# A change to a kernel

A Trainium2 kernel in raw Bass. Each change is traced through the code before it is run; then its result is given, and at the end why.

## The inputs

From the reference program:

~~~python
kernel_name = 'mk_hybrid_d1_jaxref_r8_b15e29'
~~~

The reference program's inputs, by name, type and shape:

~~~text
L0_attn_a_hidden_states: float32 [4, 512, 256]
L0_attn_a_W_qkvz: float32 [256, 12288]
L0_attn_a_W_ba: float32 [256, 64]
L0_attn_a_conv_weight: float32 [8192, 4]
L0_attn_a_A_log: float32 [32]
L0_attn_a_dt_bias: float32 [32]
L0_attn_a_norm_weight: float32 [128]
L0_attn_a_W_out: float32 [4096, 256]
L0_attn_b_wq: float32 [256, 256]
L0_attn_b_bq: float32 [256]
L0_attn_b_wk: float32 [256, 256]
L0_attn_b_bk: float32 [256]
L0_attn_b_wv: float32 [256, 256]
L0_attn_b_bv: float32 [256]
L0_attn_b_wo: float32 [256, 256]
L0_attn_b_bo: float32 [256]
L0_ffn_gate_w: float32 [64, 256]
L0_ffn_gu_w: float32 [64, 128, 256]
L0_ffn_dp_w: float32 [64, 256, 64]
L0_ffn_sh_gate_w: float32 [64, 256]
L0_ffn_sh_up_w: float32 [64, 256]
L0_ffn_sh_down_w: float32 [256, 64]
L0_ffn_sh_gate1_w: float32 [1, 256]
~~~

## The kernel

This version passes the check below. Parts that the changes do not touch are left out, as marked.

~~~python
import concourse.bass as bass
from concourse import mybir
from contextlib import ExitStack
F32 = mybir.dt.float32
F32R = mybir.dt.float32r
F16 = mybir.dt.float16
BF16 = mybir.dt.bfloat16
ALU = mybir.AluOpType
ACT = mybir.ActivationFunctionType
AX = mybir.AxisListType
P = 128
BATCH, SEQ, HID = 4, 512, 256
CHUNKS = SEQ // P
TILES = BATCH * CHUNKS
KT = HID // P
LN_EPS = 1e-5
NUM_K, RATIO, D = 16, 2, 128
NUM_V = NUM_K * RATIO
UNITS = BATCH * RATIO
HALVES = 2
HU = UNITS // HALVES
HB = BATCH // HALVES
TAPS = 4
BLKS = 2 + RATIO
# ... lines 25 to 30 stand in the diff
EXPERTS, INTER, TOPK = 64, 64, 8
PAIRS = EXPERTS // 2
GPAIRS = 4
GROUPS = PAIRS // GPAIRS
TB = 512
# ... lines 36 to 38 left out
HSLOT = 32
# ... lines 40 to 43 left out
        self.handle, self.per = handle, per
    def at(self, k, m=None):
        return self.per * k + (self.per if m is None else m)
    def wait(self, eng, k, m=None):
        if k >= 0:
            eng.wait_ge(self.handle, self.at(k, m))
class Later(Mark):
    def at(self, k, m=None):
        return super().at(k - (k + CHUNKS - 1) // CHUNKS, m)
class Core:
    def __init__(self, nc, ctx):
        self.nc = nc
        sb = lambda name, shape, dt=F32: ctx.enter_context(nc.sbuf_tensor(name, shape, dt))
        self.x = sb("x", [P, TILES, HID])
        self.cf = sb("cf", [P, 6, P])
        self.ident = self.cf[:, 0, :]
        self.incl = self.cf[:, 1, :]
# ... lines 61 to 70 stand in the diff
    def sem(self, ctx, name):
        self.used.append(ctx.enter_context(self.nc.semaphore(name)))
        return self.used[-1]
# ... lines 74 to 80 left out
def load_inputs(nc, core, x_in, cf_in, ch_in):
    with ExitStack() as ctx:
# ... lines 83 to 86 left out
        def _(sp):
            sp.dma_start(core.x[:, :, :], x_in.rearrange("(t p) c -> p t c", p=P)).then_inc(loaded, 16)
            sp.dma_start(core.cf[:, :, :], cf_in).then_inc(loaded, 16)
            sp.dma_start(core.ch[:, :, :], ch_in).then_inc(loaded, 16)
# ... lines 91 to 97 left out
def norm_transpose(nc, tag, core, x, tiles, xh, xl, psum, beside=None):
    pairs = tiles // 2
    with ExitStack() as ctx:
        sb = lambda name, shape, dt=F32: ctx.enter_context(nc.sbuf_tensor(tag + name, shape, dt))
# ... lines 102 to 110 left out
        with nc.Block() as block:
            def lo(dve, g):
# ... lines 113 to 116 left out
            def _(dve):
# ... lines 118 to 123 left out
                for g in range(pairs):
                    if g >= 2:
                        dve.wait_ge(s_tr, g - 1)
                    for j in range(2):
                        t = 2 * g + j
                        nc.vector.tensor_scalar(xn[:, g % 2, j, :], x[:, t, :], mv[:, t, 0:1], rstd[:, t:t + 1],
                                                ALU.subtract, ALU.mult).then_inc(s_xn, 1)
# ... lines 131 to 153 left out
            def _(act):
                for g in range(pairs):
                    act.wait_ge(s_tr, g + 1)
                    nc.scalar.activation(out(xh, g), psum[g % 2][:, :].rearrange("p (t k n) -> p t k n", t=2, k=KT),
                                         ACT.Copy).then_inc(s_hi, 1)
# ... lines 159 to 172 left out
def attn_a(nc, core, w_in, wba_in, rows_in, taps_in, nw_in, wout_in):
    with ExitStack() as top:
# ... lines 175 to 177 left out
        bank = [top.enter_context(nc.psum_tensor(f"a_bank{i}", [P, 512], F32)) for i in range(8)]
# ... lines 179 to 187 left out
def factors(nc, core, xh, xl, tab, bank, wba_in, rows_in, taps_in):
    with ExitStack() as ctx:
        sb = lambda name, shape, dt=F32: ctx.enter_context(nc.sbuf_tensor("f_" + name, shape, dt))
# ... lines 191 to 195 left out
        rows = sb("rows", [P, 2, NUM_V])
# ... lines 197 to 205 left out
        with nc.Block() as block:
            @block.sync
            def _(sp):
                sp.dma_start(wb[:, :, :], wba_in).then_inc(s_ld, 16)
                sp.dma_start(rows[:, :, :], rows_in).then_inc(s_ld, 16)
# ... lines 211 to 213 left out
            def _(pe):
                pe.wait_ge(s_w, 1)
                pe.wait_ge(s_wl, 1)
                for i in range(TILES):
                    cols = slice(i * P, (i + 1) * P)
# ... lines 219 to 225 left out
            def _(act):
                act.wait_ge(s_ld, 48)
                nc.scalar.activation(wbh[:, :, :], wb[:, :, :], ACT.Copy).then_inc(s_w, 1)
                nc.scalar.activation(ea[:, :], rows[:, 0, :], ACT.Exp).then_inc(s_ea, 1)
# ... lines 230 to 242 left out
            def _(dve):
# ... lines 244 to 276 left out
                nc.vector.tensor_scalar(y, ln, -1.0, None, ALU.mult).then_inc(s_g, 1)
# ... lines 278 to 280 left out
def delta_rule(nc, core, ctx, xh, xl, tab, bank, wr, wh, wl, wor, wo, nwt, w_in, nw_in, wout_in):
    sb = lambda name, shape, dt=F32: ctx.enter_context(nc.sbuf_tensor("d_" + name, shape, dt))
    tabk = sb("tabk", [P, 2, TABW])
    kq = sb("kq", [P, RING, BATCH, 2, P])
    kt = sb("kt", [P, RING, BATCH, P])
# ... lines 286 to 297 left out
    gm = sb("gm", [P, UNITS, P])
    et = sb("et", [P, UNITS, P])
    kqm = sb("kqm", [P, BATCH, 2, P])
    bn = gm
    bh = sb("bh", [P, UNITS, P], F16)
    bl = sb("bl", [P, UNITS, P], F16)
# ... lines 304 to 309 stand in the diff
    rn = sb("rn", [P, UNITS, P])
    qs = sb("qs", [P, UNITS, P])
    d1 = sb("d1", [P, UNITS, P])
    d2 = sb("d2", [P, UNITS, P])
    oo = sb("oo", [P, UNITS, P])
    sumo = sb("sumo", [P, UNITS])
    mo = sb("mo", [P, UNITS])
    ro = sb("ro", [P, UNITS])
    gt = rn
    xbank = bank[0:2]
    ybank = bank[2:4]
    cbank = bank[4:6]
    pbank = bank[6:8]
    names = dict(
# ... lines 324 to 330 stand in the diff
    M = {k: (Later if k in ("ks_mm", "qs_mm", "s_scaled") else Mark)(sem(k), per) for k, per in names.items()}
    w_loaded = core.sem(ctx, "d_w_loaded")
    wo_loaded = core.sem(ctx, "d_wo_loaded")
    nw_loaded = core.sem(ctx, "d_nw_loaded")
    handles = [m.handle for m in M.values()] + [w_loaded, wo_loaded, nw_loaded]
    hs = lambda h: slice(HU * h, HU * h + HU)
    hb = lambda h: slice(HB * h, HB * h + HB)
    b3 = lambda b_: b_[:, :].rearrange("p (u n) -> p u n", n=P)
    b16 = lambda b_, n: b_[:, 0:n * P // 2].bitcast(F16).rearrange("p (u n) -> p u n", n=P)
    wide = lambda a, n: a.unsqueeze(2).broadcast_to([P, n, P])
    tile_of = lambda m, n: m.unsqueeze(1).broadcast_to([P, n, P])
# ... lines 342 to 348 stand in the diff
              "sum": ("sums_read", 1), "z0": ("z_ready", 1), "kt": ("kt_ready", 1), "z1": ("z_ready", 2),
              "kc": ("kc_ready", 1), "vt0": ("v_ready", 1), "vt1": ("v_ready", 2)}
    pb = lambda use: pbank[BANK_OF[use]]
    class Step:
        def __init__(self, n, k, fact=-1, weights=-1, project=-1, invert=-1, chain=-1, wo=-1):
# ... lines 354 to 361 left out
    def bank_free(eng, s, use):
        same = [u for u in USE if BANK_OF[u] == BANK_OF[use]]
# ... lines 364 to 370 left out
    def pe_stage(pe, name, s, halves):
# ... lines 372 to 387 left out
                    m = nc.tensor.matmul(pb("sum")[:, j * BATCH + b:j * BATCH + b + 1], sq[:, j, b, :], core.ones[:, 0:1],
                                         start=True, stop=True)
            m.then_inc(M["pm_mm"].handle, 1)
        elif name in ("z0", "z1"):
# ... lines 392 to 406 left out
        elif name == "kc":
            M["kt_ready"].wait(pe, s.k)
            bank_free(pe, s, name)
            for b in range(BATCH):
                m = nc.tensor.transpose(b3(pb(name))[:, b, :], kt[:, s.ring, b, :], core.ident)
            m.then_inc(M["pm_mm"].handle, 1)
        elif name in ("vt0", "vt1"):
# ... lines 414 to 416 left out
            for b in range(BATCH):
                m = nc.tensor.transpose(b3(pb(name))[:, b, :], v2[:, v, b, :], core.ident)
            m.then_inc(M["pm_mm"].handle, 1)
# ... lines 420 to 426 stand in the diff
        elif name == "KK":
# ... lines 428 to 484 stand in the diff
                                     start=False, stop=False)
                    m = nc.tensor.matmul(b3(xbank[h])[:, u, :], bl[:, HU * h + u, :], tt[:, HU * h + u, :],
                                         start=False, stop=u == HU - 1)
# ... lines 488 to 495 stand in the diff
                                         start=False, stop=u == HU - 1)
                m.then_inc(M["u_mm"].handle, 1)
        elif name == "ks" or name == "qs":
            if s.c == 0:
                return
            for h in halves:
                if name == "ks":
# ... lines 503 to 506 left out
                for j in range(HB):
                    b = HB * h + j
                    m = nc.tensor.matmul(cbank[h][:, j * 2 * P:(j + 1) * 2 * P], kq[:, s.ring, b, int(name == "qs"), :],
                                         st[:, b, :, :], start=True, stop=True)
                m.then_inc(M[name + "_mm"].handle, 1)
        elif name == "dl":
# ... lines 513 to 519 stand in the diff
                    m = nc.tensor.matmul(b3(cbank[h])[:, u, :], u1[:, s.two, HU * h + u, :], rn[:, HU * h + u, :],
                                         start=True, stop=True)
                m.then_inc(M["dl_mm"].handle, 1)
        elif name == "o":
            for h in halves:
                M["d1_ready"].wait(pe, s.k, h + 1)
                M["pt_ready"].wait(pe, s.invert, h + 1)
                for u in range(HU):
                    m = nc.tensor.matmul(b3(cbank[h])[:, u, :], pt[:, s.two, HU * h + u, :], d1[:, HU * h + u, :],
# ... lines 529 to 555 left out
    def act_stage(act, name, s, halves):
# ... lines 557 to 562 left out
        elif name in ("q0", "k0", "v00", "v10"):
# ... lines 564 to 571 left out
        elif name in ("qt", "kt_", "v0t", "v1t"):
# ... lines 573 to 580 left out
        elif name in ("sqq", "sqk"):
            j = ("sqq", "sqk").index(name)
            M["gated"].wait(act, s.k, j + 1)
            M["pm_mm"].wait(act, s.k - 1, USE["vt0"] + 1 + j)
            src = kq[:, s.ring, :, 1, :] if j == 0 else k2[:, :, :]
            nc.scalar.activation(sq[:, j, :, :], src, ACT.Square).then_inc(M["squared"].handle, 1)
        elif name in ("z0", "z1"):
# ... lines 588 to 592 left out
        elif name == "kc":
            M["pm_mm"].wait(act, s.k, USE[name] + 1)
            ring_free(act, s)
            nc.scalar.activation(kq[:, s.ring, :, 0, :], b3(pb(name)), ACT.Copy).then_inc(M["kc_ready"].handle, 1)
        elif name in ("vt0", "vt1"):
# ... lines 598 to 600 left out
            nc.scalar.activation(vt[:, s.ring, :, v, :], b3(pb(name)), ACT.Copy, scale=0.5
                                 ).then_inc(M["v_ready"].handle, 1)
        elif name == "D":
            for h in halves:
                M["d_mm"].wait(act, s.k, h + 1)
# ... lines 606 to 633 stand in the diff
            for h in halves:
                M["o_ready"].wait(act, s.k, h + 1)
                M["d2_ready"].wait(act, s.k, h + 1)
# ... lines 637 to 640 left out
        elif name == "gt":
            for h in halves:
                M["gt_mm"].wait(act, s.k, h + 1)
                nc.scalar.activation(gt[:, hs(h), :], b3(cbank[h]), ACT.Copy).then_inc(M["gt_ready"].handle, 1)
    def dve_stage(dve, name, s, halves):
# ... lines 646 to 658 left out
        elif name in ("qg", "kg", "v0g", "v1g"):
# ... lines 660 to 664 left out
            if blk == 1:
                M["pm_mm"].wait(dve, s.k - 1, USE["kt"] + 1)
                M["squared"].wait(dve, s.k - 1, 2)
            if blk >= 2:
                M["pm_mm"].wait(dve, s.k, USE["sum"] + 1)
            dst = (kq[:, s.ring, :, 1, :], k2[:, :, :], v2[:, 0, :, :], v2[:, 1, :, :])[blk]
            nc.vector.scalar_tensor_tensor(dst, th[:, blk % 2, :, :], 1.0, cv[:, blk % 2, :, :],
                                           ALU.add, ALU.mult).then_inc(M["gated"].handle, 1)
        elif name == "sum":
            M["pm_mm"].wait(dve, s.k, USE["sum"] + 1)
# ... lines 675 to 677 left out
        elif name in ("z0", "z1"):
# ... lines 679 to 681 left out
            nc.vector.scalar_tensor_tensor(zg[:, s.ring, hb(h), :].rearrange("p b n -> p (b n)"), tz[:, h, :], 1.0,
                                           pb(name)[:, :], ALU.add, ALU.mult).then_inc(M["z_ready"].handle, 1)
# ... lines 684 to 689 left out
        elif name == "KK":
            for h in halves:
                M["kk_mm"].wait(dve, s.k, h + 1)
                M["pt_ready"].wait(dve, s.k - 1, h + 1)
                nc.vector.tensor_tensor(kqm[:, hb(h), :, :].rearrange("p b j n -> p b (j n)"),
                                        ybank[h][:, :].rearrange("p (b n) -> p b n", b=HB),
                                        core.mkq.rearrange("p j n -> p (j n)").unsqueeze(1).broadcast_to([P, HB, 2 * P]),
                                        ALU.mult).then_inc(M["kqm_ready"].handle, 1)
        elif name == "B":
            for h in halves:
                M["kqm_ready"].wait(dve, s.k, h + 1)
                M["et_ready"].wait(dve, s.k, h + 1)
                M["bl_ready"].wait(dve, s.k - 1, h + 1)
                M["fact_ready"].wait(dve, s.fact)
                for u in range(HU * h, HU * h + HU):
# ... lines 705 to 728 stand in the diff
            M["fact_ready"].wait(dve, s.fact)
            for h in halves:
                if s.c == 0:
                    M["v_ready"].wait(dve, s.project, 2)
                    M["out_mm"].wait(dve, s.k - 1, h + 1)
                    m = nc.vector.tensor_scalar(rn[:, hs(h), :], vt[:, s.ring, hb(h), :, :].rearrange("p b v n -> p (b v) n"),
                                                -1.0, None, ALU.mult)
# ... lines 736 to 744 left out
        elif name == "qs":
            for h in halves:
# ... lines 747 to 751 left out
                else:
                    nc.vector.memset(qs[:, hs(h), :], 0.0).then_inc(M["qs_ready"].handle, 1)
# ... lines 754 to 792 left out
    def pool_stage(pool, name, s, halves):
# ... lines 794 to 804 left out
        elif name == "sum":
# ... lines 806 to 809 left out
            nc.gpsimd.tensor_scalar(qe[:, s.qe, :], ssq[:, 0, :], 1e-6 * P * P, 4e-6 * 1e-6 * P * P, ALU.mult, ALU.add
                                    ).then_inc(M["rk_own"].handle, 1)
            nc.gpsimd.tensor_tensor(rk[:, :], rk[:, :], core.consts[:, 0:BATCH], ALU.pow).then_inc(M["rk_ready"].handle, 1)
        elif name == "D0":
            M["fact_ready"].wait(pool, s.fact)
            for h in halves:
                M["bl_ready"].wait(pool, s.k - 1, h + 1)
                nc.gpsimd.tensor_tensor(gm[:, hs(h), :], tile_of(core.after, HU),
                                        wide(fact(s.par, s.c, LOGG, HU * h, HU * h + HU), HU), ALU.mult
                                        ).then_inc(M["gm_ready"].handle, 1)
# ... lines 820 to 832 stand in the diff
            for h in halves:
                M["kqm_ready"].wait(pool, s.k, h + 1)
                M["et_ready"].wait(pool, s.k, h + 1)
                M["o_mm"].wait(pool, s.chain, h + 1)
                for b in range(HB * h, HB * h + HB):
                    m = nc.gpsimd.tensor_tensor(pt[:, s.two, 2 * b:2 * b + 2, :], tile_of(kqm[:, b, 1, :], RATIO),
                                                et[:, 2 * b:2 * b + 2, :], ALU.mult)
# ... lines 840 to 857 left out
        elif name == "ro":
            for h in halves:
                M["o_sum"].wait(pool, s.k, h + 1)
                M["ga_ready"].wait(pool, s.k - 1, h + 1)
                guard = qe[:, s.qe, hb(h)].unsqueeze(2).broadcast_to([P, HB, RATIO])
                nc.gpsimd.tensor_tensor(mo[:, hs(h)].rearrange("p (b v) -> p b v", v=RATIO),
                                        sumo[:, hs(h)].rearrange("p (b v) -> p b v", v=RATIO), guard, ALU.add
                                        ).then_inc(M["ro_own"].handle, 1)
                M["ro_own"].wait(pool, s.k, h + 1)
# ... lines 867 to 880 stand in the diff
        for slot, run in enumerate(runs):
            extra(engine, slot)
            for strand, name in order:
                if strand in run:
                    name, _, half = name.partition(".")
                    stage(engine, name, run[strand], (int(half),) if half else range(HALVES))
    def block_of(runs, i, first=False, last=False):
        split_at = (0,) if first else (2, 6)
        splits = split_at[:1] if last else split_at
        with nc.Block() as block:
# ... lines 891 to 924 left out
            def _(act):
                def extra(act, slot):
# ... lines 927 to 936 left out
                    if slot in splits:
# ... lines 938 to 942 left out
                        nc.scalar.activation(wh[:, :, :], wr[:, :, :], ACT.Copy).then_inc(M["w_hi"].handle, 1)
                slots(act, act_stage, runs, extra, ORDER["scalar"])
            @block.gpsimd
            def _(pool):
                def row(par, at):
                    src = tab[:, at, :] if isinstance(at, int) else \
                        tab[:, bass.ds(at, 1), :].rearrange("p a n -> p (a n)")
                    nc.gpsimd.tensor_copy(tabk[:, par, :], src).then_inc(M["fact_ready"].handle, 1)
# ... lines 951 to 956 stand in the diff
                        for m in ("ga_ready", "d2_ready", "s_scaled", "qs_ready"):
                            M[m].wait(pool, CHUNKS - 1)
# ... lines 959 to 970 left out
    S = STEPS_A_BODY
# ... lines 972 to 979 left out
        runs = []
# ... lines 981 to 987 left out
        block_of(runs, i, last=last)
# ... lines 989 to 992 left out
def ffn(nc, core, tag, router_in, gu_in, dp_in, sgu_in, sd_in, sel_in):
    with ExitStack() as top:
        tag = tag + "_"
        sb = lambda name, shape, dt=F32: top.enter_context(nc.sbuf_tensor(tag + name, shape, dt))
        bank = [top.enter_context(nc.psum_tensor(f"{tag}bank{i}", [P, 512], F32)) for i in range(8)]
# ... lines 998 to 1003 left out
def route(nc, core, tag, xh, xl, wt, bank, router_in, sgu_in, sd_in, ahead):
    load_ahead, hi_ahead, lo_ahead = ahead
    with ExitStack() as ctx:
        sb = lambda name, shape, dt=F32: ctx.enter_context(nc.sbuf_tensor(tag + name, shape, dt))
# ... lines 1008 to 1024 left out
        ld, s_hi, s_lo, s_lg, s_ev, s_v, s_a, s_tr = (sem(n) for n in ("ld", "hi", "lo", "lg", "ev", "v", "a", "tr"))
# ... lines 1026 to 1029 left out
        with nc.Block() as block:
# ... lines 1031 to 1038 left out
            def _(act):
                act.wait_ge(ld, 48)
                for hi, raw in ((rwh[:, :, :], rw[:, :, :]), (swh[:, :, :, :], sw[:, :, :, :]), (dwh[:, :], dw[:, :])):
                    nc.scalar.activation(hi, raw, ACT.Copy).then_inc(s_hi, 1)
# ... lines 1043 to 1050 left out
                def high(t):
# ... lines 1052 to 1054 left out
                    nc.scalar.activation(ih[:, t % 2, :], a2[:, t % 2, :], ACT.Copy).then_inc(s_ih, 1)
# ... lines 1056 to 1064 left out
                for j in range(2):
                    act.wait_ge(s_tr, j + 1)
                    half = slice(j * 8 * P, (j + 1) * 8 * P)
                    nc.scalar.activation(wt[:, half], bank[6 + j][:, :].bitcast(F16), ACT.Copy).then_inc(s_te, 1)
# ... lines 1069 to 1079 left out
            def _(pe):
                pe.wait_ge(s_lo, 3)
                for i in range(TILES):
                    cols = slice(i * P, (i + 1) * P)
# ... lines 1084 to 1087 left out
                def up(t):
                    cols = slice(t * TB, (t + 1) * TB)
# ... lines 1090 to 1095 left out
                def down(t):
                    pe.wait_ge(s_il, t + 1)
                    pe.wait_ge(s_ev, 3)
                    for j in range(2):
                        if t:
                            pe.wait_ge(s_add, 4 * (t - 1) + 2 * j + 2)
                        for r in range(2):
                            cols = slice((2 * j + r) * P, (2 * j + r + 1) * P)
# ... lines 1104 to 1118 left out
            def _(dve):
                for j, (lo, raw, hi) in enumerate(((rwl[:, :, :], rw[:, :, :], rwh[:, :, :]),
# ... lines 1121 to 1123 left out
                    nc.vector.tensor_tensor(lo, raw, hi.bitcast(F32), ALU.subtract).then_inc(s_lo, 1)
# ... lines 1125 to 1129 left out
                def gate(t):
                    dve.wait_ge(s_th, t + 1)
                    nc.vector.scalar_tensor_tensor(a1[:, t % 2, :], th[:, t % 2, :], 1.0, bank[t % 2][:, :],
                                                   ALU.add, ALU.mult).then_inc(s_a1, 1)
# ... lines 1134 to 1162 left out
                nc.vector.tensor_scalar(sg[:, :], sg[:, :], 0.25, 0.25, ALU.mult, ALU.add).then_inc(s_sc, 1)
# ... lines 1164 to 1182 left out
def experts(nc, core, tag, xh, xl, wt, bank, gu_in, dp_in, sel_in, before):
    with ExitStack() as ctx:
        sb = lambda name, shape, dt=F32: ctx.enter_context(nc.sbuf_tensor(tag + name, shape, dt))
# ... lines 1186 to 1193 left out
        names = dict(g_mm=UN, u_mm=UN, w_mm=UN, th=UN, a1=UN, a2=UN, a3=UN, ih=UN, il=UN, dn=UN, added=2 * TBLOCKS,
                     hi=2, lo=2)
        M = {k: Mark(core.sem(ctx, tag + "e_" + k), per) for k, per in names.items()}
# ... lines 1197 to 1208 left out
        def split_hi(act, buf):
            nc.scalar.activation(guh[:, buf], gur[:, :, :, :], ACT.Copy).then_inc(M["hi"].handle, 1)
            nc.scalar.activation(dph[:, buf], dpr[:, :, :], ACT.Copy).then_inc(M["hi"].handle, 1)
        def split_lo(pool, buf, k):
            M["hi"].wait(pool, k)
            nc.gpsimd.tensor_tensor(gul[:, buf], gur[:, :, :, :], guh[:, buf].bitcast(F32), ALU.subtract
                                    ).then_inc(M["lo"].handle, 1)
            nc.gpsimd.tensor_tensor(dpl[:, buf], dpr[:, :, :], dph[:, buf].bitcast(F32), ALU.subtract
                                    ).then_inc(M["lo"].handle, 1)
        def load_first(sp):
            load(sp, 0)
            load_sel(sp, 0, 0)
            M["lo"].wait(sp, 0)
# ... lines 1222 to 1229 left out
        def groups(i, last=False):
            with nc.Block() as block:
                @block.sync
                def _(sp):
                    load_sel(sp, 2 * i + 1, 1)
                    if not last:
                        M["lo"].wait(sp, 0)
# ... lines 1237 to 1239 left out
                        M["lo"].wait(sp, 1)
# ... lines 1241 to 1248 left out
                def high(act, r, m):
# ... lines 1250 to 1252 left out
                    nc.scalar.activation(ih[:, g, :], a3[:, m % 2, :], ACT.Copy).then_inc(M["ih"].handle, 1)
# ... lines 1254 to 1283 left out
                def down(pe, r, m):
# ... lines 1285 to 1290 left out
                    for j in range(TB // P):
                        cols = slice(j * P, (j + 1) * P)
# ... lines 1293 to 1300 left out
                def _(pe):
                    for r in range(2):
                        if r == 1:
                            M["lo"].wait(pe, 0)
                            pe.wait_ge(ld_sel[1], 16)
                        for m in range(UN):
                            tb, pr = divmod(m, GPAIRS)
                            cols = slice(tb * TB, (tb + 1) * TB)
# ... lines 1309 to 1328 left out
                def _(dve):
                    for r in range(2):
                        for m in range(UN):
# ... lines 1332 to 1335 left out
                            nc.vector.scalar_tensor_tensor(a1[:, m % 2, :], th[:, m % 2, :], 1.0, bank[m % 2][:, :],
                                                           ALU.add, ALU.mult).then_inc(M["a1"].handle, 1)
                            M["u_mm"].wait(dve, r, m + 1)
# ... lines 1339 to 1352 left out
def attn_b(nc, core, wqk_in, bqk_in, wv_in, wo_in, brow_in, causal_in, sel_in):
    with ExitStack() as ctx:
        sb = lambda name, shape, dt=F32: ctx.enter_context(nc.sbuf_tensor("b_" + name, shape, dt))
        sem = lambda name: core.sem(ctx, "b_" + name)
        sbank = ctx.enter_context(nc.psum_tensor("b_sbank", [P, 2, 512], F32))
        tbank = ctx.enter_context(nc.psum_tensor("b_tbank", [P, 2, 512], F32))
        obank, pbank, mbank, ybank = (ctx.enter_context(nc.psum_tensor("b_" + n, [P, 512], F32))
# ... lines 1360 to 1384 left out
        ld, s_hi, s_lo = sem("ld"), sem("hi"), sem("lo")
# ... lines 1386 to 1390 left out
        def split_hi(act):
            act.wait_ge(ld, 112)
            nc.scalar.activation(wqh[:, :, :], wr[:, :, :], ACT.Copy).then_inc(s_hi, 1)
            nc.scalar.activation(wvh[:, :, :], vr[:, :, :], ACT.Copy).then_inc(s_hi, 1)
            nc.scalar.activation(bqk[:, 0:NGRP], bqk[:, 0:NGRP], ACT.Copy, scale=SCALE).then_inc(s_hi, 1)
# ... lines 1396 to 1409 left out
        S = {name: sem("s_" + name) for name in names}
        rows = lambda h: slice(HSLOT * h, HSLOT * (h + 1))
# ... lines 1412 to 1414 left out
        with nc.Block() as block:
            @block.tensor
            def _(pe):
# ... lines 1418 to 1509 left out
                for s in range(SLOTS):
# ... lines 1511 to 1516 left out
                    for i in range(ITER):
                        a = scores(s - 1, i) if 1 <= s < UNITS_B + 1 else []
                        d = turned(s - 2, i) if 2 <= s < UNITS_B + 2 else []
                        for j in range(PAIR):
# ... lines 1521 to 1524 left out
                            if d:
                                m = nc.tensor.matmul(*d[j], start=True, stop=True)
                                if j == PAIR - 1:
                                    m.then_inc(S["t_mm"], 1)
# ... lines 1529 to 1549 left out
            def _(act):
                for s in range(SLOTS):
                    for i in range(ITER):
# ... lines 1553 to 1559 left out
                        if 2 <= s < UNITS_B + 2:
                            n, c, p = s - 2, i // 2, 1 - i % 2
                            act.wait_ge(S["t_mm"], ITER * n + i + 1)
# ... lines 1563 to 1566 left out
                        if i == 0 and s < UNITS_B:
                            act.wait_ge(S["k_mm"], s + 1)
                            if s >= R3:
                                act.wait_ge(S["t_mm"], ITER * (s - R3 + 1))
                            nc.scalar.activation(k[:, s % R3, :], pbank[:, :], ACT.Identity,
                                                 bias=bqk[:, NGRP + g:NGRP + g + 1]).then_inc(S["k_ev"], 1)
                        if i == 2 and 3 <= s < UNITS_B + 3:
# ... lines 1574 to 1577 left out
                            nc.scalar.activation(raw[:, n % 2, :], obank[:, :], ACT.Copy).then_inc(S["o_ev"], 1)
            @block.gpsimd
            def _(pool):
# ... lines 1581 to 1584 left out
                def widen(n):
# ... lines 1586 to 1588 left out
                    nc.gpsimd.tensor_copy(rw[:, n % 2, :, :, :].rearrange("p t h s -> p (t h) s"),
                                          rs[:, n % 2, :, :].rearrange("p t h -> p (t h)").unsqueeze(2)
                                          .broadcast_to([P, CHUNKS * QGRP, HSLOT])).then_inc(S["wide"], 1)
# ... lines 1592 to 1602 left out
            def _(dve):
# ... lines 1604 to 1609 left out
                for s in range(SLOTS):
                    if 2 <= s < UNITS_B + 2:
                        n = s - 2
                        dve.wait_ge(S["n_mm"], n + 1)
                        if n >= 2:
                            dve.wait_ge(S["t_mm"], ITER * (n - 1))
# ... lines 1616 to 1669 left out
        core = Core(nc, ctx)
# ... lines 1671 to 1686 left out
def constants(np):
    i = np.arange(P)
    eye = i[:, None] == i[None]
# ... lines 1690 to 1696 stand in the diff
    rows = lambda w: np.ascontiguousarray(w.reshape(KT, P, -1).transpose(1, 0, 2))
    a = {}
    a["x"] = g("L0_attn_a_hidden_states").reshape(BATCH * SEQ, HID)
    a["cf"], a["ch"] = constants(np)
    a["w"] = g("L0_attn_a_W_qkvz").reshape(KT, P, NUM_K, WCOLS).transpose(2, 1, 0, 3)
    wba = g("L0_attn_a_W_ba").reshape(HID, NUM_K, 2, RATIO).transpose(0, 2, 1, 3)
    a["wba"] = rows(wba.reshape(HID, 2 * NUM_V))
    a["rows"] = np.broadcast_to(np.stack([g("L0_attn_a_A_log"), g("L0_attn_a_dt_bias")])[None], (P, 2, NUM_V))
# ... lines 1705 to 1711 left out
        one = g("L0_ffn_sh_gate1_w")
# ... lines 1713 to 1752 left out
~~~

## The check

Each version is built for the chip and then run in the instruction-level simulator with its race detector on. The run must end, and the outputs must be finite and agree with the reference within bounds. A version can fail by a data race, a semaphore race, a deadlock, NaN or inf, wrong values, a read of memory that it has not written, or a refusal by the build. The simulator fills memory that was never written with NaN and refuses most reads of bytes that still belong to an earlier tile.

## Change 1, to the kernel above

~~~diff
--- before.py
+++ after.py
@@ -25,6 +25,7 @@
 WCOLS = 2 * D + 2 * RATIO * D
 RING = 2
 STEPS_A_BODY = 2 * CHUNKS
+LEAF = 32
 LOGG, NBETA, CUM, TAIL, WHOLE = range(5)
 FACT = CHUNKS * UNITS
 TABW = 5 * FACT + BLKS * TAPS
@@ -61,10 +62,11 @@
         self.after = self.cf[:, 2, :]
         self.ones = self.cf[:, 3, :]
         self.mkq = self.cf[:, 4:6, :]
-        self.ch = sb("ch", [P, 9, P], F16)
+        self.ch = sb("ch", [P, 4, P], F16)
         self.ident_h = self.ch[:, 0, :]
         self.nident_h = self.ch[:, 1, :]
-        self.merge = [self.ch[:, 2 + m, :] for m in range(7)]
+        masks = self.ch[:, 2:4, :].rearrange("p a n -> p (a n)")
+        self.merge = [masks[:, LEAF * m:LEAF * (m + 1)] for m in range(5)]
         self.ident_b = sb("ident_b", [P, P], BF16)[:, :]
         self.consts = sb("half_power", [P, 64])
         self.used = []
@@ -304,6 +306,9 @@
     tt = sb("tt", [P, UNITS, P], F16)
     ut = sb("ut", [P, UNITS, P], F16)
     pm = sb("pm", [P, UNITS, P], F16)
+    tp = sb("tp", [P, UNITS, LEAF], F16)
+    up = sb("up", [P, UNITS, LEAF], F16)
+    pp = sb("pp", [P, UNITS, LEAF], F16)
     pt = sb("pt", [P, 2, UNITS, P])
     u1 = sb("u1", [P, 2, UNITS, P])
     st = sb("st", [P, BATCH, RATIO, P])
@@ -324,7 +329,7 @@
         pm_mm=11, raw_ready=4, halo_ready=4, tap_ready=4, conv_ready=4, conv_own=8, tanh_ready=4, gated=4, squared=2, sums_read=1,
         rk_ready=1, rk_own=2, kt_ready=1, kc_ready=1, z_tanh=2, z_ready=2, v_ready=2, w_hi=1, w_lo=1, fact_ready=1, wo_ready=1,
         gm_ready=2, d_mm=2, et_ready=2, kk_mm=2, kqm_ready=2, bn_ready=2, bh_ready=2, bl_ready=2, pt_ready=2,
-        u_ready=2, tr_mm=4, t_ready=14, p_mm=14, p_ready=14, t_mm=12, u_mm=12, u_next=14,
+        seed_ready=2, tr_mm=4, t_ready=7, p_mm=8, p_ready=8, t_mm=6, u_mm=6, u_next=9, zeroed=2,
         ks_mm=2, r_ready=2, qs_mm=2, qs_ready=2, dl_mm=2, d1_ready=2, d2_ready=2, s_mm=2, s_scaled=2, s_ready=2,
         o_mm=2, o_ready=2, o_sum=2, ro_ready=2, ga_ready=2, gt_mm=2, gt_ready=2, out_mm=2, out_added=2, ro_own=2, nw_ready=1)
     sem = lambda k: core.sem(ctx, "d_" + k)
@@ -342,7 +347,13 @@
     fact = lambda par, c, which, a, b: tabk[:, par, which * FACT + c * UNITS + a:which * FACT + c * UNITS + b]
     tap = lambda par, blk, j: tabk[:, par, 5 * FACT + blk * TAPS + j:5 * FACT + blk * TAPS + j + 1]
     H = P // 2
-    LEVELS = 5
+    LEAVES = P // LEAF
+    FULL = 4
+    leaf = lambda b: slice(LEAF * b, LEAF * (b + 1))
+    b32 = lambda b_: b_[:, 0:UNITS * LEAF].rearrange("p (u n) -> p u n", n=LEAF)
+    b64 = lambda b_: b_[:, :].rearrange("p (u n) -> p u n", n=H)
+    low, high = slice(0, H), slice(H, P)
+    F_AT, N_AT, U_FULL = 6, 4, 7
     BANK_OF = {"q": 0, "k": 1, "v0": 0, "v1": 1, "sum": 0, "z0": 1, "kt": 0, "z1": 1, "kc": 0, "vt0": 1, "vt1": 0}
     USE = {n: i for i, n in enumerate(BANK_OF)}
     READER = {"q": ("raw_ready", 1), "k": ("raw_ready", 2), "v0": ("raw_ready", 3), "v1": ("raw_ready", 4),
@@ -420,7 +431,7 @@
         elif name == "D":
             for h in halves:
                 M["gm_ready"].wait(pe, s.k, h + 1)
-                M["p_ready"].wait(pe, s.k - 1, 12 + h + 1)
+                M["p_ready"].wait(pe, s.k - 1, F_AT + h + 1)
                 for u in range(HU * h, HU * h + HU):
                     m = nc.tensor.matmul(b3(xbank[h])[:, u - HU * h, :], gm[:, u, :], core.incl, start=True, stop=True)
                 m.then_inc(M["d_mm"].handle, 1)
@@ -428,57 +439,101 @@
             M["kc_ready"].wait(pe, s.project)
             M["gated"].wait(pe, s.project, 1)
             for h in halves:
-                M["u_next"].wait(pe, s.k - 1, 12 + h + 1)
+                M["u_next"].wait(pe, s.k - 1, U_FULL + h + 1)
                 for j in range(HB):
                     b = HB * h + j
                     m = nc.tensor.matmul(ybank[h][:, j * 2 * P:(j + 1) * 2 * P], kq[:, s.ring, b, 0, :],
                                          kq[:, s.ring, b, :, :], start=True, stop=True)
                 m.then_inc(M["kk_mm"].handle, 1)
-        elif name == "TR0":
-            for h in halves:
-                M["u_ready"].wait(pe, s.k, h + 1)
-                M["et_ready"].wait(pe, s.k, h + 1)
-                for u in range(HU):
-                    m = nc.tensor.transpose(b16(xbank[h], HU)[:, u, :], ut[:, HU * h + u, :], core.ident_h)
-                m.then_inc(M["tr_mm"].handle, 1)
+        elif name == "E":
+            for h in range(HALVES):
+                M["bh_ready"].wait(pe, s.k, h + 1)
+            M["et_ready"].wait(pe, s.k, 1)
+            for u in range(UNITS):
+                for b in range(LEAVES):
+                    m = nc.tensor.matmul(b32(xbank[0])[leaf(b), u, :], bh[leaf(b), u, leaf(b)], core.ident_h[leaf(b), leaf(b)],
+                                         start=True, stop=True)
+            m.then_inc(M["tr_mm"].handle, 1)
+            M["kqm_ready"].wait(pe, s.k, 1)
+            for b in range(LEAVES):
+                m = nc.tensor.matmul(b32(ybank[0])[leaf(b), :, :], core.ident_h[leaf(b), leaf(b)], bh[leaf(b), :, leaf(b)],
+                                     start=True, stop=True)
+            m.then_inc(M["tr_mm"].handle, 1)
         elif digit(name, "P"):
             lv = int(name[1:])
-            for h in halves:
-                M["t_ready"].wait(pe, s.k, 2 * lv + h + 1)
-                M["bh_ready"].wait(pe, s.k, h + 1)
-                out, lo, hi = (b3(xbank[h]), slice(0, P), slice(0, P)) if lv < LEVELS else \
-                    (b3(xbank[h])[H:P, :, 0:H], slice(0, H), slice(H, P))
-                for u in range(HU):
-                    m = nc.tensor.matmul(out[:, u, :], bh[lo, HU * h + u, hi], tt[lo, HU * h + u, lo],
-                                         start=True, stop=True)
-                m.then_inc(M["p_mm"].handle, 1)
+            if lv == 0:
+                M["seed_ready"].wait(pe, s.k, 2)
+            else:
+                M["t_ready"].wait(pe, s.k, lv)
+                M["p_ready"].wait(pe, s.k, lv)
+            if lv < FULL:
+                for u in range(UNITS):
+                    for b in range(LEAVES):
+                        m = nc.tensor.matmul(b32(xbank[0])[leaf(b), u, :], bh[leaf(b), u, leaf(b)], tp[leaf(b), u, :],
+                                             start=True, stop=True)
+            elif lv == FULL:
+                for u in range(UNITS):
+                    for b in range(0, LEAVES, 2):
+                        m = nc.tensor.matmul(b32(xbank[0])[leaf(b + 1), u, :], bh[leaf(b), u, leaf(b + 1)], tp[leaf(b), u, :],
+                                             start=True, stop=True)
+            else:
+                for u in range(UNITS):
+                    m = nc.tensor.matmul(b64(xbank[0])[high, u, :], bh[low, u, high], tt[low, u, low], start=True, stop=True)
+            m.then_inc(M["p_mm"].handle, 1)
         elif digit(name, "T"):
             lv = int(name[1:])
-            for h in halves:
-                M["p_ready"].wait(pe, s.k, 2 * lv + h + 1)
-                if lv:
-                    M["u_next"].wait(pe, s.k, 2 * (lv - 1) + h + 1)
-                out, lo, hi = (b3(xbank[h]), slice(0, P), slice(0, P)) if lv < LEVELS else \
-                    (b3(xbank[h])[H:P, :, 0:H], slice(0, H), slice(H, P))
-                for u in range(HU):
-                    m = nc.tensor.matmul(out[:, u, :], ut[hi, HU * h + u, hi], pm[hi, HU * h + u, lo],
+            M["p_ready"].wait(pe, s.k, lv + 1)
+            if lv == 0:
+                M["et_ready"].wait(pe, s.k, 2)
+            else:
+                M["t_ready"].wait(pe, s.k, lv + (lv > FULL))
+                M["u_next"].wait(pe, s.k, lv)
+            if lv < FULL:
+                for u in range(UNITS):
+                    for b in range(LEAVES):
+                        m = nc.tensor.matmul(b32(xbank[1])[leaf(b), u, :], up[leaf(b), u, :], pp[leaf(b), u, :],
+                                             start=True, stop=True)
+                m.then_inc(M["t_mm"].handle, 1)
+                for u in range(UNITS):
+                    for b in range(LEAVES):
+                        m = nc.tensor.matmul(b32(ybank[0])[leaf(b), u, :], pp[leaf(b), u, :], up[leaf(b), u, :],
+                                             start=True, stop=True)
+                m.then_inc(M["u_mm"].handle, 1)
+            elif lv == FULL:
+                for b in range(0, LEAVES, 2):
+                    nc.tensor.matmul(b64(xbank[1])[leaf(b), :, 0:LEAF], core.ident_h[leaf(b), leaf(b)], tp[leaf(b), :, :],
+                                     start=True, stop=True)
+                    for c in (b, b + 1):
+                        nc.tensor.matmul(b64(xbank[1])[leaf(c), :, LEAF:H], core.ident_h[leaf(b + 1), leaf(c)],
+                                         tp[leaf(b + 1), :, :], start=True, stop=True)
+                for u in range(UNITS):
+                    for b in range(1, LEAVES, 2):
+                        m = nc.tensor.matmul(b64(xbank[1])[leaf(b), u, 0:LEAF], up[leaf(b), u, :], pp[leaf(b), u, :],
+                                             start=True, stop=True)
+                m.then_inc(M["t_mm"].handle, 1)
+            else:
+                for u in range(UNITS):
+                    m = nc.tensor.matmul(b64(xbank[1])[high, u, :], ut[high, u, high], pm[high, u, low], start=True, stop=True)
+                m.then_inc(M["t_mm"].handle, 1)
+        elif name == "TR0":
+            M["t_ready"].wait(pe, s.k, FULL + 2)
+            M["u_next"].wait(pe, s.k, FULL)
+            for u in range(UNITS):
+                for rows in (low, high):
+                    m = nc.tensor.matmul(b64(ybank[0])[rows, u, :], tt[rows, u, rows], core.ident_h[rows, rows],
                                          start=True, stop=True)
-                m.then_inc(M["t_mm"].handle, 1)
-                if lv == LEVELS:
-                    continue
-                for u in range(HU):
-                    m = nc.tensor.matmul(b3(ybank[h])[:, u, :], pm[:, HU * h + u, :], ut[:, HU * h + u, :],
-                                         start=True, stop=True)
-                m.then_inc(M["u_mm"].handle, 1)
+            m.then_inc(M["tr_mm"].handle, 1)
         elif name == "TR1":
-            for h in halves:
-                M["t_ready"].wait(pe, s.k, 2 * (LEVELS + 1) + h + 1)
-                for u in range(HU):
-                    m = nc.tensor.transpose(b16(ybank[h], HU)[:, u, :], tt[:, HU * h + u, :], core.ident_h)
-                m.then_inc(M["tr_mm"].handle, 1)
+            M["t_ready"].wait(pe, s.k, FULL + 3)
+            M["kqm_ready"].wait(pe, s.k, 2)
+            for u in range(UNITS):
+                m = nc.tensor.matmul(b64(ybank[1])[low, u, :], tt[high, u, low], core.ident_h[high, high], start=True, stop=True)
+            m.then_inc(M["tr_mm"].handle, 1)
         elif name == "F":
             for h in halves:
                 M["bl_ready"].wait(pe, s.k, h + 1)
+                M["t_ready"].wait(pe, s.k, FULL + 3)
+                M["p_ready"].wait(pe, s.k, F_AT)
                 nc.tensor.matmul(b3(xbank[h]), core.nident_h, tt[:, hs(h), :], start=True, stop=False)
                 for u in range(HU):
                     nc.tensor.matmul(b3(xbank[h])[:, u, :], bh[:, HU * h + u, :], tt[:, HU * h + u, :],
@@ -488,8 +543,8 @@
                 m.then_inc(M["p_mm"].handle, 1)
         elif name == "N":
             for h in halves:
-                M["p_ready"].wait(pe, s.k, 12 + h + 1)
-                M["u_next"].wait(pe, s.k, 10 + h + 1)
+                M["p_ready"].wait(pe, s.k, F_AT + h + 1)
+                M["u_next"].wait(pe, s.k, U_FULL)
                 nc.tensor.matmul(b3(ybank[h]), core.ident_h, ut[:, hs(h), :], start=True, stop=False)
                 for u in range(HU):
                     m = nc.tensor.matmul(b3(ybank[h])[:, u, :], pm[:, HU * h + u, :], ut[:, HU * h + u, :],
@@ -513,7 +568,7 @@
             for h in halves:
                 M["r_ready"].wait(pe, s.k, h + 1)
                 M["qs_ready"].wait(pe, s.k, h + 1)
-                M["u_next"].wait(pe, s.invert, 12 + h + 1)
+                M["u_next"].wait(pe, s.invert, U_FULL + h + 1)
                 if s.c == 0:
                     M["out_added"].wait(pe, s.k - 1, h + 1)
                 for u in range(HU):
@@ -606,28 +661,31 @@
                 M["bn_ready"].wait(act, s.k - 1, h + 1)
                 M["pt_ready"].wait(act, s.k - 1, h + 1)
                 nc.scalar.activation(et[:, hs(h), :], b3(xbank[h]), ACT.Exp).then_inc(M["et_ready"].handle, 1)
-        elif name == "TR0":
-            for h in halves:
-                M["tr_mm"].wait(act, s.k, h + 1)
-                M["p_mm"].wait(act, s.k - 1, 12 + h + 1)
-                nc.scalar.activation(tt[:, hs(h), :], b16(xbank[h], HU), ACT.Copy).then_inc(M["t_ready"].handle, 1)
         elif digit(name, "T"):
             lv = int(name[1:])
-            for h in halves:
-                M["t_mm"].wait(act, s.k, 2 * lv + h + 1)
-                rows, cols = (slice(0, P), slice(0, P)) if lv < LEVELS else (slice(H, P), slice(0, H))
-                nc.scalar.activation(tt[rows, hs(h), cols], b3(xbank[h])[rows, :, cols], ACT.Copy
-                                     ).then_inc(M["t_ready"].handle, 1)
-                if lv < LEVELS:
-                    M["u_mm"].wait(act, s.k, 2 * lv + h + 1)
-                    nc.scalar.activation(ut[:, hs(h), :], b3(ybank[h]), ACT.Copy).then_inc(M["u_next"].handle, 1)
+            M["t_mm"].wait(act, s.k, lv + 1)
+            if lv < FULL:
+                nc.scalar.activation(tp[:, :, :], b32(xbank[1]), ACT.Copy).then_inc(M["t_ready"].handle, 1)
+                M["u_mm"].wait(act, s.k, lv + 1)
+                nc.scalar.activation(up[:, :, :], b32(ybank[0]), ACT.Copy).then_inc(M["u_next"].handle, 1)
+            elif lv == FULL:
+                M["p_mm"].wait(act, s.k - 1, F_AT + HALVES)
+                for rows in (low, high):
+                    nc.scalar.activation(tt[rows, :, rows], b64(xbank[1])[rows, :, :], ACT.Copy
+                                         ).then_inc(M["t_ready"].handle, 1)
+            else:
+                nc.scalar.activation(tt[high, :, low], b64(xbank[1])[high, :, :], ACT.Copy).then_inc(M["t_ready"].handle, 1)
+        elif name == "TR0":
+            M["tr_mm"].wait(act, s.k, 3)
+            M["u_mm"].wait(act, s.k - 1, N_AT + HALVES)
+            for rows in (high, low):
+                nc.scalar.activation(ut[rows, :, rows], b64(ybank[0])[rows, :, :], ACT.Copy).then_inc(M["u_next"].handle, 1)
         elif name == "TR1":
-            for h in halves:
-                M["tr_mm"].wait(act, s.k, 2 + h + 1)
-                nc.scalar.activation(ut[:, hs(h), :], b16(ybank[h], HU), ACT.Copy).then_inc(M["u_next"].handle, 1)
+            M["tr_mm"].wait(act, s.k, 4)
+            nc.scalar.activation(ut[low, :, high], b64(ybank[1])[low, :, :], ACT.Copy).then_inc(M["u_next"].handle, 1)
         elif name == "N":
             for h in halves:
-                M["u_mm"].wait(act, s.k, 10 + h + 1)
+                M["u_mm"].wait(act, s.k, N_AT + h + 1)
                 M["dl_mm"].wait(act, s.chain, h + 1)
                 nc.scalar.activation(u1[:, s.two, hs(h), :], b3(ybank[h]), ACT.Copy).then_inc(M["u_next"].handle, 1)
         elif name == "osq":
@@ -705,24 +763,26 @@
                     m = nc.vector.scalar_tensor_tensor(bn[:, u, :], kqm[:, u // 2, 0, :], fact(s.par, s.c, NBETA, u, u + 1),
                                                        et[:, u, :], ALU.mult, ALU.mult)
                 m.then_inc(M["bn_ready"].handle, 1)
-        elif name == "U":
-            for h in halves:
-                M["bh_ready"].wait(dve, s.k, h + 1)
-                M["u_mm"].wait(dve, s.k - 1, 10 + h + 1)
-                nc.vector.tensor_tensor(ut[:, hs(h), :], bh[:, hs(h), :], tile_of(core.merge[0], HU), ALU.mult
-                                        ).then_inc(M["u_ready"].handle, 1)
+        elif name == "S":
+            seeds = core.merge[0].unsqueeze(1).broadcast_to([P, UNITS, LEAF])
+            M["tr_mm"].wait(dve, s.k, 1)
+            nc.vector.tensor_tensor(tp[:, :, :], b32(xbank[0]), seeds, ALU.mult).then_inc(M["seed_ready"].handle, 1)
+            M["tr_mm"].wait(dve, s.k, 2)
+            nc.vector.tensor_tensor(up[:, :, :], b32(ybank[0]), seeds, ALU.mult).then_inc(M["seed_ready"].handle, 1)
         elif digit(name, "P"):
             lv = int(name[1:])
-            for h in halves:
-                M["p_mm"].wait(dve, s.k, 2 * lv + h + 1)
-                if lv < LEVELS:
-                    m = nc.vector.tensor_tensor(pm[:, hs(h), :], b3(xbank[h]), tile_of(core.merge[lv + 1], HU), ALU.mult)
-                else:
-                    m = nc.vector.tensor_copy(pm[H:P, hs(h), 0:H], b3(xbank[h])[H:P, :, 0:H])
-                m.then_inc(M["p_ready"].handle, 1)
+            M["p_mm"].wait(dve, s.k, lv + 1)
+            if lv < FULL:
+                m = nc.vector.tensor_tensor(pp[:, :, :], b32(xbank[0]),
+                                            core.merge[lv + 1].unsqueeze(1).broadcast_to([P, UNITS, LEAF]), ALU.mult)
+            elif lv == FULL:
+                m = nc.vector.tensor_copy(pp[:, :, :], b32(xbank[0]))
+            else:
+                m = nc.vector.tensor_copy(pm[high, :, low], b64(xbank[0])[high, :, :])
+            m.then_inc(M["p_ready"].handle, 1)
         elif name == "F":
             for h in halves:
-                M["p_mm"].wait(dve, s.k, 12 + h + 1)
+                M["p_mm"].wait(dve, s.k, F_AT + h + 1)
                 nc.vector.tensor_tensor(pm[:, hs(h), :], b3(xbank[h]), tile_of(core.ident, HU), ALU.add
                                         ).then_inc(M["p_ready"].handle, 1)
         elif name == "ks":
@@ -820,13 +880,13 @@
         elif name == "BH":
             for h in halves:
                 M["bn_ready"].wait(pool, s.k, h + 1)
-                M["p_mm"].wait(pool, s.k - 1, 12 + h + 1)
+                M["p_mm"].wait(pool, s.k - 1, F_AT + h + 1)
                 nc.gpsimd.tensor_tensor(bh[:, hs(h), :], bn[:, hs(h), :], tile_of(core.ident, HU), ALU.add
                                         ).then_inc(M["bh_ready"].handle, 1)
         elif name == "BL":
             for h in halves:
                 M["bh_ready"].wait(pool, s.k, h + 1)
-                M["p_mm"].wait(pool, s.k - 1, 12 + h + 1)
+                M["p_mm"].wait(pool, s.k - 1, F_AT + h + 1)
                 nc.gpsimd.tensor_tensor(bl[:, hs(h), :], bn[:, hs(h), :], bh[:, hs(h), :], ALU.subtract
                                         ).then_inc(M["bl_ready"].handle, 1)
         elif name == "PT":
@@ -867,14 +927,13 @@
                 nc.gpsimd.tensor_tensor(ro[:, hs(h)], mo[:, hs(h)], core.consts[:, 0:HU], ALU.pow
                                         ).then_inc(M["ro_ready"].handle, 1)
     ORDER = {engine: [item.split() for item in order.replace("\n", " ").split("|")] for engine, order in dict(
-        tensor="""c ks|p q|c qs.0|i D|i KK|p k|p v0|p v1|c qs.1|c dl.0|i TR0|c dl.1|i P0|c o.0|i T0|i P1.0|c o.1|
-            i P1.1|i T1.0|p sum|i T1.1|i P2.0|c s.0|i P2.1|c s.1|i T2|i P3.0|p z0|i P3.1|i T3.0|p kt|i T3.1|
-            i P4.0|c gt.0|i P4.1|c gt.1|i T4|c out.0|i P5|c out.1|i T5|p z1|p kc|i TR1|i F|p vt0|p vt1|i N""",
-        vector="""c ks|c qs.0|p qc|i KK|i B|p kc_|i U|c qs.1|p qg|c dl.0|p kg|i P0|c dl.1|c o.0|i P1.0|c o.1|i P1.1|
-            p v0c|p sum|i P2|c s|i P3.0|c ga.0|i P3.1|c ga.1|i P4|p v0g|p v1c|i P5|p z0|p kt|p v1g|p z1|i F|
-            c out""",
-        scalar="""p q|p q0|i D|p k|p k0|p qt|p kt_|i TR0|p sqq|p v0|p v00|p sqk|i T0|c osq.0|i T1|p v1|c osq.1|i T2.0|
-            p v10|i T2.1|i T3|p v0t|c gt|i T4|p z0|p v1t|i T5|p z1|i TR1|p kc|p vt0|p vt1|i N""",
+        tensor="""c ks|p q|c qs.0|i D|i KK|p k|p v0|p v1|c qs.1|c dl.0|i E|c dl.1|i P0|c o.0|i T0|c o.1|i P1|
+            p sum|i T1|c s.0|i P2|c s.1|i T2|p z0|i P3|p kt|i T3|c gt.0|i P4|c gt.1|i T4|c out.0|i P5|i TR0|
+            c out.1|i T5|p z1|p kc|i TR1|i F|p vt0|p vt1|i N""",
+        vector="""c ks|c qs.0|p qc|i KK|i B|p kc_|c qs.1|p qg|c dl.0|i S|p kg|c dl.1|i P0|c o.0|c o.1|i P1|
+            p v0c|p sum|i P2|c s|i P3|c ga|i P4|p v0g|p v1c|i P5|p z0|p kt|p v1g|p z1|i F|c out""",
+        scalar="""p q|p q0|i D|p k|p k0|p qt|p kt_|p sqq|p v0|p v00|p sqk|i T0|c osq.0|i T1|p v1|c osq.1|i T2|
+            p v10|i T3|p v0t|c gt|i T4|p z0|p v1t|i TR0|i T5|p z1|i TR1|p kc|p vt0|p vt1|i N""",
         gpsimd="""p q|i D0|p k|i BH.0|p v0|i BH.1|i BL.0|c ss|c d2.0|i BL.1|c d2.1|i PT.0|c ro.0|p v1|c ro.1|i PT.1|
             p sum""").items()}
     def slots(engine, stage, runs, extra, order):
@@ -951,6 +1010,9 @@
                 def extra(pool, slot):
                     if first and slot == 0:
                         row(0, 0)
+                        nc.gpsimd.memset(tt[:, :, :], 0.0).then_inc(M["zeroed"].handle, 1)
+                        nc.gpsimd.memset(ut[:, :, :], 0.0).then_inc(M["zeroed"].handle, 1)
+                        M["zeroed"].wait(pool, 0)
                     if not first and slot == 0:
                         row(1, 2 * i + 1)
                     if not first and not last and slot == 4:
@@ -1690,7 +1752,10 @@
     cf = np.stack([eye, i[:, None] <= i[None], i[:, None] > i[None], np.ones((P, P), bool),
                    i[None] > i[:, None], i[None] >= i[:, None]], 1).astype(np.float32)
     same = lambda s: i[:, None] // s == i[None] // s
-    ch = np.stack([1.0 * eye, -1.0 * eye] + [1.0 * (same(2 << m) & ~same(1 << m) | eye) for m in range(7)], 1)
+    masks = [1.0 * (same(2 << m) & ~same(1 << m) | eye) for m in range(5)]
+    masks = [sum(m[:, b * LEAF:(b + 1) * LEAF] for b in range(P // LEAF)) for m in masks]
+    masks = np.concatenate(masks + [np.zeros((P, 2 * P - 5 * LEAF))], 1).reshape(P, 2, P)
+    ch = np.concatenate([1.0 * eye[:, None], -1.0 * eye[:, None], masks], 1)
     return cf, ch.astype(np.float16)
 def laid_out(np, inputs):
     g = lambda k: np.asarray(inputs[k])
~~~

### Trace

1. Hunks in order, facts only.
- `LEAF = 32` is added.
- `core.ch` goes from `[P, 9, P]` to `[P, 4, P]`; `merge` becomes five `[P, 32]` column slices.
- New F16 tiles `tp`, `up`, `pp` `[P, 8, 32]`.
- Semaphore `per` values: `seed_ready=2, tr_mm=4, t_ready=7, p_mm=8, p_ready=8, t_mm=6, u_mm=6, u_next=9, zeroed=2`; `u_ready` goes.
- Views `b32`, `b64`; constants `F_AT=6, N_AT=4, U_FULL=7`.
- PE: new `E`, rewritten P, T, TR0, TR1; new wait indices in D, KK, F, N, dl.
- ACT: T, TR0, TR1, N. DVE: `U` replaced by `S`; P, F. Pool: BH, BL waits.
- `ORDER` strings; Pool memsets of `tt` and `ut`; host masks.

2. Host constants. Each mask m for 0..4 is nonzero only inside blocks of at most 32, so summing the four column blocks gives a lossless `[P, 32]`. Five give 160 columns, plus 256-160=96 zeros, reshaped to `(P, 2, P)`. With two identities `ch` is `(P, 4, P)`, matching the tile. `merge[lv + 1]` reaches index 4 at lv=3. Closed.

3. Space. `ch` loses 5·128·2=1280 bytes; the three tiles add 3·8·32·2=1536. Net +256 bytes per partition; no total can be formed. In PSUM, `b32` is 256 columns and `b64` is 512: one bank each.

4. Counts per step. `tr_mm`: E 2, TR0 1, TR1 1 = 4. `t_ready`: T0..T3 4, T4 2, T5 1 = 7. `p_mm` and `p_ready`: P0..P5 6, F 2 = 8. `t_mm`: 6. `u_mm`: 4 + N 2 = 6. `u_next`: 4 + TR0 2 + TR1 1 + N 2 = 9. All agree, and each semaphore is raised by a single engine.

5. Seed. E transposes `bh[leaf(b), u, leaf(b)]` into `b32(xbank[0])`, and copies the diagonal blocks into `b32(ybank[0])`. Are those banks free? `et_ready` 1 covers ACT's read of `xbank[0]`; `kqm_ready` 1 covers DVE's read of `ybank[0]`. Both `bh_ready` halves are awaited. S writes `tp` after `tr_mm` 1 and `up` after 2. The mask is symmetric, so `tp` is the masked transpose as before. `tp` and `up` are fully written before P0, which waits `seed_ready` 2.

6. Levels 0..3. P0 writes `xbank[0]` after S has read it; DVE writes `pp`; T0 waits `p_ready` 1 and `et_ready` 2 (frees `xbank[1]`). ACT rewrites `tp` after `t_mm` 1 and `up` after `u_mm` 1. P1 waits `t_ready` 1 and `p_ready` 1; T1 waits `u_next` 1. Could DVE overwrite `pp` while T0 still reads it? Its P1 copy waits `p_mm` 2, raised by a matmul after T0; the Trainium skill's TensorE page says matmuls start and complete in program order. Closed. T3 waits `t_ready` 3, `u_next` 3, `p_ready` 4.

7. Level 4. P4 waits `t_ready` 4 and `p_ready` 4, and writes only leaves 1 and 3 of `xbank[0]`. `tensor_copy(pp[:, :, :], b32(xbank[0]))` also reads leaves 0 and 2: unwritten? P3 wrote those bytes, and a start flag clears bits, not data. Finite, and T4 uses only odd leaves of `pp`. Closed.

8. T4 fills `b64(xbank[1])`. For b=0: leaf 0 columns 0:32 get `tp[leaf 0]`; c=0 uses `ident_h[leaf(1), leaf(0)]`, which is zero, so leaf 0 columns 32:64 get zeros; c=1 puts `tp[leaf 1]` in leaf 1 columns 32:64. The odd loop puts `up^T pp` in leaf 1 columns 0:32. All 64 columns of every leaf are written and nothing accumulates, so the repeated start flags are harmless.

9. Question: do two row tiles collide in one bank and quadrant in T4? Leaf 0 receives from row tile 0 (`tp[leaf(0)]`), then from row tile 32 (`tp[leaf(1)]`) in the next instruction, with no wait. The PSUM page says software must keep different row tiles off one bank at the same time, and that such writes in one bank × quadrant raise an error on silicon. The columns are disjoint and both are on one in-order queue, so memory order of the values is not in doubt. E and P0..P3 use different quadrants per row tile. Whether the check sees two TensorE instructions as a bank conflict is not shown by the code; this stays an open risk.

10. Into `tt`. ACT T4 waits `p_mm` 8 of k-1 (F has finished with `tt`), writes low rows then high rows. P5 needs `t_ready` 5, the low block: correct. It writes `b64(xbank[0])[high]` after `p_ready` 5; DVE copies into `pm[high, :, low]`. TR0 waits `t_ready` 6 and `u_next` 4, transposing both diagonal blocks into `ybank[0]`. ACT evacuates high first, so T5's `u_next` 5 is exactly `ut[high, :, high]`; it also waits `t_ready` 6 and `p_ready` 6. ACT writes `tt[high, :, low]`, count 7.

11. TR1 waits `t_ready` 7 and `kqm_ready` 2 (frees `ybank[1]`), giving `ut[low, :, high]`, `u_next` 7. F waits `t_ready` 7 and `p_ready` 6, which free both `xbank` banks. N waits `u_next` 7 and `p_ready` 7 or 8. D waits `p_ready` 6+h+1 of k-1, KK `u_next` 7+h+1, dl the same, BH and BL `p_mm` 6+h+1: each is the right F or N event.

12. Unwritten quarters: `tt[low, :, high]` and `ut[high, :, low]` are read by F and N and written only by the memsets. Pool does them in the first slot, waits `zeroed` 2, and only then runs its stages; D0's `gm_ready` leads through D, ACT and E to every later access. `zeroed.wait(pool, 0)` is 2, matching two increments. The later reset of handles is in lines left out.

13. Operand rules. All tiles start at 0, 32, 64 or 96 with output partition equal to column tile; M and K are 32 or 64; all F16 operands. ACT and DVE output to F16 SBUF from float32 PSUM. GpSimd touches only SBUF. Nothing illegal.

14. Deadlock. Path at E: Pool BH.1 needs `bn_ready` from DVE B, which precedes S. DVE S follows dl.0; PE dl.0 precedes E. ACT sqk needs `gated` 2 from `kg` after S, and stands before T0; S needs only E. `sum` on PE needs sqk, which precedes ACT T0, so no cycle. PE gt.1 precedes T4, and ACT gt precedes T4; gt.1 needs DVE ga, before DVE P4. ACT v1t precedes TR0 and needs `v1c`, before DVE P5. TR0 on PE precedes T5; DVE P5 precedes it too. DVE z1 before F needs ACT z1, placed after T5; PE z1 follows T5. ACT TR1 before `kc`: PE TR1 follows PE `kc`, and vt1's need for `kc` comes later. No cycle in the printed stages.

15. Values. Off-diagonal terms T22·B21·T11 appear at every level as before: masks for 2..32, then 64 and 128 explicitly. The Newton step F, N is unchanged.

16. Weighing. Counts, waits, layout and initialisation all close; the riskiest new reads, the untouched quarters of `tt` and `ut`, close at the Pool memsets with `M["zeroed"].wait(pool, 0)`. The one remaining exposure is step 9, two row tiles into one quadrant of `xbank[1]`, possible rather than certain. The forecast is a pass, with a bank conflict as the alternative.

Verdict before the run: it passes the check (chance of passing: 72 in 100).

### Result

The version failed with a data race.

~~~text
PsumBankConflict: PSUM bank conflict (core 0): PE WRITE(a_bank1) and the earlier PE WRITE(a_bank1) both use PSUM bank 1, partitions 0-31, and nothing orders them: the earlier instruction is PE instruction #700 and engine PE is only synchronized with PE instructions through #699. PSUM collision: two Tensor Engine matmuls from different row tiles (stationary operands at SBUF partitions 0 and 32, tiling mode 32x32) write the same PSUM bank quadrant (partitions 0-31 and 0-31) without ordering. The PE array runs different row tiles of one tiling mode concurrently; on trn2 this is NRT error 1004 (PSUM_COLLISION) at 4 or more fp32 columns per matmul and silently wrong sums at 1-2 columns.
Prior Instruction I-1358 :  PE Matmult wait:S[d_u_next]>=4 out=[dt.float32@a_bank1_set:[[512, 32], [64, 8], [1, 32]]] in=[dt.float16@d_tp_set:[[256, 32], [1, 256]], dt.float16@ch_set:[[512, 32], [1, 32]]] start_tensor_calc=True stop_tensor_calc=True tile_size=(32, 32) tile_position=(0, 0) 
Current Instruction I-1359 :  PE Matmult out=[dt.float32@a_bank1_set+32:[[512, 32], [64, 8], [1, 32]]] in=[dt.float16@d_tp_set+8192:[[256, 32], [1, 256]], dt.float16@ch_set+16384:[[512, 32], [1, 32]]] start_tensor_calc=True stop_tensor_calc=True tile_size=(32, 32) tile_position=(32, 0) 
~~~

## Trying a fix

Step 9 of the trace found it: I-1358 at `tile_position=(0, 0)` and I-1359 at `(32, 0)` write partitions 0-31 of `a_bank1`. The zero block must come from the row tile of its own leaf; `b=2` has the same slip, cured by the same line.

~~~diff
--- before.py
+++ after.py
@@ -505,6 +505,6 @@
                                      start=True, stop=True)
                     for c in (b, b + 1):
-                        nc.tensor.matmul(b64(xbank[1])[leaf(c), :, LEAF:H], core.ident_h[leaf(b + 1), leaf(c)],
-                                         tp[leaf(b + 1), :, :], start=True, stop=True)
+                        nc.tensor.matmul(b64(xbank[1])[leaf(c), :, LEAF:H], core.ident_h[leaf(c), leaf(b + 1)],
+                                         tp[leaf(c), :, :], start=True, stop=True)
                 for u in range(UNITS):
                     for b in range(1, LEAVES, 2):
~~~

For `c = b` the stationary block `ident_h[leaf(b), leaf(b + 1)]` is still zero, and for `c = b + 1` it is still the identity, so the values stay. Every write of T4 now has its row tile equal to its output leaf. Within any one bank quadrant, P4, P5, TR0, TR1, F and N change row tiles only behind waits on readers of the earlier writes. No count or space changes. The remaining risk is a later fault in left-out lines that the early stop hid. Chance of passing: 87 in 100.

The patched version passed the check.

The run confirms that the reported pair is gone and that the check meets no second fault; the patched version was not run on a chip. The patch cures the fault by choosing operands: it adds no wait, no matmul and no memset, and gives up no part of the change. The two even leaves were both at fault, and the one line mends both. The printed code shows no other place to mend.

## Why change 1 failed

The rule comes from the Trainium skill's PSUM page: different row tiles may not write one bank × quadrant at the same time, and software must order them. Disjoint columns do not lift it. Before the change, levels 0 to 4 used full 128-partition operands. The 64-row matmuls of level 5 came behind waits on the evacuation of the earlier writes.

A chip would be harmed: the PSUM page measured error 1004 for such writes at 4 or more fp32 columns per matmul, and each of these writes 8·32=256.

The trace in hindsight. Step 9 found the pair and quoted the hardware rule, then left it as an open risk. It leaned on "both are on one in-order queue", and step 16 ranked it "possible rather than certain". Step 9 held the deciding fact: software must order different row tiles (here of one tiling mode) that write one bank × quadrant, and two adjacent matmuls with only `start=True, stop=True` and no wait do not. In-order completion, used soundly in step 6 for an SBUF write-after-read, does not cover this PSUM case. The pair is issued on every pass through T4, so the missing order was certain.

Step 8's "nothing accumulates, so the repeated start flags are harmless" is right about flags and values but silent on the collision. Step 13's "Nothing illegal" rested on start partitions, sizes, dtypes and GpSimd's memory, so it did not clear the row tiles.

To carry over. When a change splits matmuls into 32- or 64-row tiles, list for each PSUM bank and quadrant the start partition of the operands of each write; writes from two different row tiles of one tiling mode with neither a wait that covers the completion of the earlier one nor an explicit drain between them are a collision even at disjoint columns and on one queue.
